# DLRM tower kernel: PSUM bank assignment of the start-up lookup buffers and the wait that guards the first Gram products

A Trainium2 kernel in raw Bass, reviewed for correctness before it was run.

## The reference

~~~python
import numpy as np
import jax
import jax.numpy as jnp
def _softmax(x, axis=-1):
    return jax.nn.softmax(x, axis=axis)
def _gelu(x):
    return jax.nn.gelu(x, approximate=True)
def _silu(x):
    return jax.nn.silu(x)
def _sigmoid(x):
    return jax.nn.sigmoid(x)
def _layernorm(x, axis=-1, eps=1e-05):
    m = jnp.mean(x, axis=axis, keepdims=True)
    v = jnp.var(x, axis=axis, keepdims=True)
    return (x - m) / jnp.sqrt(v + eps)
def _scatter_add(tgt, idx, src, axis=0):
    return tgt.at[idx].add(src)
def _segment_sum(src, seg, n):
    return jax.ops.segment_sum(src, seg, n)
kernel_name = 'mk_dlrm_tower_d1_rec_r8_2349a2'
def setup_inputs(seed: int=0):
    np.random.seed(seed)
    _w = jnp.asarray
    def _rec_inputs():
        import jax
        import jax.numpy as jnp
        _tk = jax.random.key(seed)
        ids = jnp.stack([jax.random.randint(jax.random.fold_in(_tk, 200 + f), (512,), 0, v, jnp.int32) for f, v in enumerate([125000, 12500, 1250, 1250, 12500, 1000, 1000, 1000, 1250, 12500, 12500, 1250, 12500, 12500, 1250, 12500, 1000, 1250, 12500, 1000, 1250, 1250, 1250, 1250, 1000, 1250])], axis=1)
        tbl_0 = 0.05 * jax.random.normal(jax.random.fold_in(_tk, 500 + 0), (125000, 128), jnp.float32)
        tbl_1 = 0.05 * jax.random.normal(jax.random.fold_in(_tk, 500 + 1), (12500, 128), jnp.float32)
        tbl_2 = 0.05 * jax.random.normal(jax.random.fold_in(_tk, 500 + 2), (1250, 128), jnp.float32)
        tbl_3 = 0.05 * jax.random.normal(jax.random.fold_in(_tk, 500 + 3), (1250, 128), jnp.float32)
        tbl_4 = 0.05 * jax.random.normal(jax.random.fold_in(_tk, 500 + 4), (12500, 128), jnp.float32)
        tbl_5 = 0.05 * jax.random.normal(jax.random.fold_in(_tk, 500 + 5), (1000, 128), jnp.float32)
        tbl_6 = 0.05 * jax.random.normal(jax.random.fold_in(_tk, 500 + 6), (1000, 128), jnp.float32)
        tbl_7 = 0.05 * jax.random.normal(jax.random.fold_in(_tk, 500 + 7), (1000, 128), jnp.float32)
        tbl_8 = 0.05 * jax.random.normal(jax.random.fold_in(_tk, 500 + 8), (1250, 128), jnp.float32)
        tbl_9 = 0.05 * jax.random.normal(jax.random.fold_in(_tk, 500 + 9), (12500, 128), jnp.float32)
        tbl_10 = 0.05 * jax.random.normal(jax.random.fold_in(_tk, 500 + 10), (12500, 128), jnp.float32)
        tbl_11 = 0.05 * jax.random.normal(jax.random.fold_in(_tk, 500 + 11), (1250, 128), jnp.float32)
        tbl_12 = 0.05 * jax.random.normal(jax.random.fold_in(_tk, 500 + 12), (12500, 128), jnp.float32)
        tbl_13 = 0.05 * jax.random.normal(jax.random.fold_in(_tk, 500 + 13), (12500, 128), jnp.float32)
        tbl_14 = 0.05 * jax.random.normal(jax.random.fold_in(_tk, 500 + 14), (1250, 128), jnp.float32)
        tbl_15 = 0.05 * jax.random.normal(jax.random.fold_in(_tk, 500 + 15), (12500, 128), jnp.float32)
        tbl_16 = 0.05 * jax.random.normal(jax.random.fold_in(_tk, 500 + 16), (1000, 128), jnp.float32)
        tbl_17 = 0.05 * jax.random.normal(jax.random.fold_in(_tk, 500 + 17), (1250, 128), jnp.float32)
        tbl_18 = 0.05 * jax.random.normal(jax.random.fold_in(_tk, 500 + 18), (12500, 128), jnp.float32)
        tbl_19 = 0.05 * jax.random.normal(jax.random.fold_in(_tk, 500 + 19), (1000, 128), jnp.float32)
        tbl_20 = 0.05 * jax.random.normal(jax.random.fold_in(_tk, 500 + 20), (1250, 128), jnp.float32)
        tbl_21 = 0.05 * jax.random.normal(jax.random.fold_in(_tk, 500 + 21), (1250, 128), jnp.float32)
        tbl_22 = 0.05 * jax.random.normal(jax.random.fold_in(_tk, 500 + 22), (1250, 128), jnp.float32)
        tbl_23 = 0.05 * jax.random.normal(jax.random.fold_in(_tk, 500 + 23), (1250, 128), jnp.float32)
        tbl_24 = 0.05 * jax.random.normal(jax.random.fold_in(_tk, 500 + 24), (1000, 128), jnp.float32)
        tbl_25 = 0.05 * jax.random.normal(jax.random.fold_in(_tk, 500 + 25), (1250, 128), jnp.float32)
        _rk = jax.random.fold_in(_tk, 7)
        r_dense_features = -0.000520686 + 1.00062 * jax.random.normal(jax.random.fold_in(_rk, 101), (512, 128), jnp.float32)
        W_top1 = 0.0405887 * jax.random.normal(jax.random.fold_in(_tk, 801), (607, 512), jnp.float32)
        W_top2 = 0.0441942 * jax.random.normal(jax.random.fold_in(_tk, 802), (512, 256), jnp.float32)
        W_top3 = 0.0625 * jax.random.normal(jax.random.fold_in(_tk, 803), (256, 1), jnp.float32)
        b_top1 = jnp.zeros((512,), jnp.float32)
        b_top2 = jnp.zeros((256,), jnp.float32)
        return (r_dense_features, ids, tbl_0, tbl_1, tbl_2, tbl_3, tbl_4, tbl_5, tbl_6, tbl_7, tbl_8, tbl_9, tbl_10, tbl_11, tbl_12, tbl_13, tbl_14, tbl_15, tbl_16, tbl_17, tbl_18, tbl_19, tbl_20, tbl_21, tbl_22, tbl_23, tbl_24, tbl_25, W_top1, b_top1, W_top2, b_top2, W_top3)
    r_dense_features, ids, tbl_0, tbl_1, tbl_2, tbl_3, tbl_4, tbl_5, tbl_6, tbl_7, tbl_8, tbl_9, tbl_10, tbl_11, tbl_12, tbl_13, tbl_14, tbl_15, tbl_16, tbl_17, tbl_18, tbl_19, tbl_20, tbl_21, tbl_22, tbl_23, tbl_24, tbl_25, W_top1, b_top1, W_top2, b_top2, W_top3 = _rec_inputs()
    def _L0_rec_setup():
        import jax, jax.numpy as jnp
        import numpy as np
        B, F, D = (2048, 26, 128)
        key = jax.random.key(seed)
        k1, k2 = jax.random.split(key)
        dense_features = jax.random.normal(k1, (B, D), dtype=jnp.float32)
        sparse_values = jax.random.normal(k2, (B, F, D), dtype=jnp.float32)
        return {'dense_features': dense_features, 'sparse_values': sparse_values}
    _L0_rec_all = _L0_rec_setup()
    _L0_rec_in = {k: v for k, v in _L0_rec_all.items() if k in ()}
    del _L0_rec_all
    return {'r_dense_features': r_dense_features, 'ids': ids, 'tbl_0': tbl_0, 'tbl_1': tbl_1, 'tbl_2': tbl_2, 'tbl_3': tbl_3, 'tbl_4': tbl_4, 'tbl_5': tbl_5, 'tbl_6': tbl_6, 'tbl_7': tbl_7, 'tbl_8': tbl_8, 'tbl_9': tbl_9, 'tbl_10': tbl_10, 'tbl_11': tbl_11, 'tbl_12': tbl_12, 'tbl_13': tbl_13, 'tbl_14': tbl_14, 'tbl_15': tbl_15, 'tbl_16': tbl_16, 'tbl_17': tbl_17, 'tbl_18': tbl_18, 'tbl_19': tbl_19, 'tbl_20': tbl_20, 'tbl_21': tbl_21, 'tbl_22': tbl_22, 'tbl_23': tbl_23, 'tbl_24': tbl_24, 'tbl_25': tbl_25, 'W_top1': W_top1, 'b_top1': b_top1, 'W_top2': W_top2, 'b_top2': b_top2, 'W_top3': W_top3}
def reference(r_dense_features, ids, tbl_0, tbl_1, tbl_2, tbl_3, tbl_4, tbl_5, tbl_6, tbl_7, tbl_8, tbl_9, tbl_10, tbl_11, tbl_12, tbl_13, tbl_14, tbl_15, tbl_16, tbl_17, tbl_18, tbl_19, tbl_20, tbl_21, tbl_22, tbl_23, tbl_24, tbl_25, W_top1, b_top1, W_top2, b_top2, W_top3):
    import jax
    import jax.numpy as jnp
    def _L0_rec_ref(dense_features, sparse_values):
        import jax, jax.numpy as jnp
        import numpy as np
        B, F, D = (2048, 26, 128)
        sd = jnp.einsum('bfd,bd->bf', sparse_values, dense_features)
        ss = jnp.einsum('bfd,bgd->bfg', sparse_values, sparse_values)
        iu, ju = jnp.triu_indices(F, k=1)
        pairs = ss[:, iu, ju]
        return jnp.concatenate([dense_features, sd, pairs], axis=1)
    e = jnp.stack([tbl_0[ids[:, 0]], tbl_1[ids[:, 1]], tbl_2[ids[:, 2]], tbl_3[ids[:, 3]], tbl_4[ids[:, 4]], tbl_5[ids[:, 5]], tbl_6[ids[:, 6]], tbl_7[ids[:, 7]], tbl_8[ids[:, 8]], tbl_9[ids[:, 9]], tbl_10[ids[:, 10]], tbl_11[ids[:, 11]], tbl_12[ids[:, 12]], tbl_13[ids[:, 13]], tbl_14[ids[:, 14]], tbl_15[ids[:, 15]], tbl_16[ids[:, 16]], tbl_17[ids[:, 17]], tbl_18[ids[:, 18]], tbl_19[ids[:, 19]], tbl_20[ids[:, 20]], tbl_21[ids[:, 21]], tbl_22[ids[:, 22]], tbl_23[ids[:, 23]], tbl_24[ids[:, 24]], tbl_25[ids[:, 25]]], axis=1)
    z = _L0_rec_ref(r_dense_features, e)
    z = z.reshape(z.shape[0], -1)
    h = jnp.concatenate([z, r_dense_features], axis=1)
    h = jnp.maximum(h @ W_top1 + b_top1, 0.0)
    h = jnp.maximum(h @ W_top2 + b_top2, 0.0)
    y = h @ W_top3
    return y
_drawn_inputs = setup_inputs
def setup_inputs(seed=0):
    import zlib
    import numpy as np
    out = dict(_drawn_inputs(seed))
    spreads = {'b_top1': (0.0, 0.1), 'b_top2': (0.0, 0.1)}
    factors = {}
    for name, (base, spread) in spreads.items():
        noise = np.random.default_rng([zlib.crc32(name.encode()), seed]).standard_normal(out[name].shape)
        drawn = base * np.exp(spread * noise) if base else spread * noise
        out[name] = jnp.asarray(drawn.astype(out[name].dtype))
    for name, factor in factors.items():
        out[name] = (out[name] * factor).astype(out[name].dtype)
    return out
~~~

## The kernel before

This version failed with a data race:

~~~text
PsumBankConflict: PSUM bank conflict (core 0): PE WRITE(ps_gram) and the earlier Activation READ(ps_gram) both use PSUM bank 2, partitions 0-31, and nothing orders them: the earlier instruction is Activation instruction #43 and engine PE is only synchronized with Activation instructions through #42. Two engines may not access one 2048-byte PSUM bank within the same 32-partition quadrant at the same time, reads included and whether or not their bytes overlap (here partitions 0-127 on Activation and 0-127 on PE): the bank is one single-ported RAM per partition and the hardware does not arbitrate. On trn2 the NEFF runs to completion and NRT reports TRAINIUM_NC_ERROR_TYPE_PSUM_COLLISION (NRT_EXEC_COMPLETED_WITH_ERR, code 1004), a colliding read can return corrupted data and a colliding Activation or DVE write is mostly dropped; measured for every pairing of a PE write, an Activation read or write and a DVE read or write in one block, clean across quadrants and across banks. Order the two with a semaphore wait, or put them on different banks. (neuron-cc's scheduler fences such pairs, in a pass concourse does not run; Tile serializes the accesses to each PSUM bank.)
Prior Instruction I-1249 : ACT TensorCopy wait:S[s_picked]>=5 out=[dt.float32@early_set+2560:[[3072, 128], [1, 512]]] in=[dt.float32@ps_gram_set:[[2048, 128], [1, 512]]]  update:S[s_pick_read]++1
[cut]
~~~

~~~python
from contextlib import ExitStack
import concourse.bass as bass
from concourse import mybir
F32 = mybir.dt.float32
F32R = mybir.dt.float32r
I32 = mybir.dt.int32
ALU = mybir.AluOpType
ACT = mybir.ActivationFunctionType
P = 128
BATCH, D, FIELDS = 512, 128, 26
H1, H2 = 512, 256
TILES = BATCH // P
SLOTS = FIELDS + 1
PITCH = 32
QUADS = P // PITCH
STEPS = -(-FIELDS // QUADS)
OC1, OC2 = H1 // P, H2 // P
HOT_ROWS = 1000
HOT = [5, 6, 7, 16, 19]
NHOT = len(HOT)
KT = 8
KP = HOT_ROWS // KT
KP_A = KP // 16 * 16
KS_ACT = [[4, 5, 6] if i % 2 == 0 else [4, 5] for i in range(NHOT)]
RUNS_DVE = [[(0, 2), (2, 4), (7, 8)] if i % 2 == 0 else [(0, 2), (2, 4), (6, 8)] for i in range(NHOT)]
RING = 3
EARLY = 1 + NHOT
SLOT_TABLES = HOT + [f for f in range(FIELDS) if f not in HOT]
COLD = SLOT_TABLES[NHOT:]
BATCHES, _slot = [], EARLY
while _slot < SLOTS:
    _end = min(SLOTS, 1 + QUADS * (-(-_slot // QUADS)))
    BATCHES.append((_slot, _end - _slot))
    _slot = _end
NB = len(BATCHES)
NB_DVE, NB_ACT = len(BATCHES[0::2]), len(BATCHES[1::2])
assert NB == 2 * (NHOT - 2)
COLS = QUADS * FIELDS
PARTS = 4
BANKS = 2
PER_BANK = P // QUADS // PARTS // BANKS
BANK = 512
FOLD_DVE, FOLD_ACT = [0, 1], [2, 3]
def build(nc, ins, out):
    with ExitStack() as ctx:
        def sb(name, shape, dt=F32):
            return ctx.enter_context(nc.sbuf_tensor(name, shape, dt))
        def ps(name, shape):
            return ctx.enter_context(nc.psum_tensor(name, shape, F32))
        def sem(name):
            return ctx.enter_context(nc.semaphore(name))
        ids = sb("ids_sb", [P, TILES, FIELDS], I32)
        dense = sb("dense", [P, TILES, D])
        ident = sb("ident", [P, P])
        rows = sb("rows", [P, len(COLD), D])
        early = sb("early", [P, EARLY, BATCH])
        vecs = sb("vecs", [P, P, PITCH])
        dots = sb("dots", [P, STEPS, P])
        w1_dense = sb("w1_dense", [P, 2, H1])
        w1_fold = sb("w1_fold", [P, H1])
        w1_dots = sb("w1_dots", [P, STEPS, H1])
        w2 = sb("w2", [P, OC1, H2])
        w3 = sb("w3", [P, OC2])
        b1 = sb("b1", [P, OC1])
        b2 = sb("b2", [P, OC2])
        h1 = sb("h1", [P, OC1, P])
        h2 = sb("h2", [P, OC2, P])
        y = sb("y", [P, TILES])
        hot_ids = sb("hot_ids", [NHOT, BATCH], I32)
        hot_ids_r = sb("hot_ids_r", [NHOT, BATCH], F32R)
        ones_row = sb("ones_row", [NHOT, NHOT, P])
        ones_row_r = sb("ones_row_r", [NHOT, NHOT, P], F32R)
        table = sb("table", [P, NHOT, KT, D])
        table_hi = sb("table_hi", [P, NHOT, KT, D], F32R)
        table_lo = sb("table_lo", [P, NHOT, KT, D], F32R)
        row_id = sb("row_id", [P, KT])
        minus_row_id = sb("minus_row_id", [P, KT])
        distance = sb("distance", [P, 3, BATCH])
        one_hot = sb("one_hot", [P, RING, KT, BATCH], F32R)
        ps_dve = ps("ps_dve", [P, 4, P])
        ps_act = ps("ps_act", [P, 4, P])
        ps_gram = ps("ps_gram", [P, 2 * BANKS, BANK])
        ps_h_bank = ps("ps_h_bank", [P, 2, BANK])
        ps_h_dve = ps_h_bank[:, 0, 0:H1 // 2].rearrange("h (o p) -> h o p", p=P)
        ps_h_act = ps_h_bank[:, 1, 0:H1 // 2].rearrange("h (o p) -> h o p", p=P)
        ps_h2_dve, ps_h2_act = ps_gram[:, 0, 0:P], ps_gram[:, 1, 0:P]
        ps_y = ps_gram[:, 2, 0:1]
        ps_pick = ps_gram[:, 0:2, :]
        ps_ids = ps_gram[:, 2:4, :]
        s_ids = sem("s_ids")
        s_dense = sem("s_dense")
        s_hot_ids = sem("s_hot_ids")
        s_table = [sem(f"s_table{i}") for i in range(NHOT)]
        s_w1 = sem("s_w1")
        s_w2 = sem("s_w2")
        s_zero = sem("s_zero")
        s_ident = sem("s_ident")
        s_row_id = sem("s_row_id")
        s_minus = sem("s_minus")
        s_pad = sem("s_pad")
        s_w1_fold = sem("s_w1_fold")
        s_ones = sem("s_ones")
        s_ones_row = sem("s_ones_row")
        s_ones_row_r = sem("s_ones_row_r")
        s_hot_ids_r = sem("s_hot_ids_r")
        s_ps_ids = sem("s_ps_ids")
        s_distance = sem("s_distance")
        s_hi = sem("s_hi")
        s_lo = sem("s_lo")
        s_hot_dve = sem("s_hot_dve")
        s_hot_act = sem("s_hot_act")
        s_picked = sem("s_picked")
        s_pick_read = sem("s_pick_read")
        s_rows = [sem(f"s_rows{g}") for g in range(NB)]
        s_dense_tp = sem("s_dense_tp")
        s_tp = sem("s_tp")
        s_dve_read = sem("s_dve_read")
        s_act_read = sem("s_act_read")
        s_early = sem("s_early")
        s_gram = sem("s_gram")
        s_fold_dve = sem("s_fold_dve")
        s_fold_act = sem("s_fold_act")
        s_h1_dve = sem("s_h1_dve")
        s_h1_act = sem("s_h1_act")
        s_h2 = sem("s_h2")
        s_y = sem("s_y")
        s_h_dve_read = sem("s_h_dve_read")
        s_h_act_read = sem("s_h_act_read")
        s_h2_dve_read = sem("s_h2_dve_read")
        s_h2_act_read = sem("s_h2_act_read")
        s_y_read = sem("s_y_read")
        s_out = sem("s_out")
        DENSE_READ = 1
        def wait_reuse(eng, s, count):
            if not (isinstance(count, int) and count <= 0):
                eng.wait_ge(s, count)
        def steps_made(steps, i, n=0):
            return sum(len(x) for x in steps[:i]) + n
        def slots_block(g):
            s0, n = BATCHES[g]
            return vecs[:, :, s0:s0 + n].rearrange("d p f -> d f p")
        def fold_blocks(samples, part):
            src = ps_gram[:, part % 2 * BANKS:(part % 2 + 1) * BANKS, 0:PER_BANK * COLS].rearrange(
                "a k (g s c) -> a k g s c", g=PER_BANK, s=QUADS)
            dst = dots[:, :, :].rearrange("a j (h k g s) -> a h s k g j", h=PARTS, k=BANKS, g=PER_BANK)
            for s in samples:
                for q in range(QUADS):
                    steps = len(range(q, FIELDS, QUADS))
                    yield (dst[PITCH * q:PITCH * (q + 1), part, s, :, :, 0:steps],
                           src[PITCH * s:PITCH * (s + 1), :, :, s, q:FIELDS:QUADS])
        block = ctx.enter_context(nc.Block())
        @block.sync
        def _(sp):
            def load_table(i):
                whole = ins[f"tbl_{HOT[i]}"].rearrange("(p k) d -> p k d", k=KT)
                sp.dma_start(table[0:KP_A, i], whole[0:KP_A]).then_inc(s_table[i], 16)
                sp.dma_start(table[KP_A:KP, i], whole[KP_A:KP]).then_inc(s_table[i], 16)
            sp.dma_start(ids[:, :, :], ins["ids"].rearrange("(p t) f -> p t f", t=TILES)).then_inc(s_ids, 16)
            sp.dma_start(hot_ids[:, :], ins["hot_ids"]).then_inc(s_hot_ids, 16)
            load_table(0)
            sp.dma_start(dense[:, :, :], ins["r_dense_features"].rearrange("(p t) d -> p t d", t=TILES)
                         ).then_inc(s_dense, 16)
            load_table(1)
            for i in range(2, NHOT):
                sp.wait_ge(s_hi, i - 1)
                load_table(i)
            sp.wait_ge(s_hi, NHOT - 1)
            sp.dma_start(w1_dense[:, :, :], ins["w1_dense"]).then_inc(s_w1, 16)
            sp.dma_start(w1_dots[:, :, :], ins["w1_dots"]).then_inc(s_w1, 16)
            sp.dma_start(b1[:, :], ins["b_top1"]).then_inc(s_w1, 16)
            sp.dma_start(w2[:, :, :], ins["W_top2"]).then_inc(s_w2, 16)
            sp.dma_start(b2[:, :], ins["b_top2"]).then_inc(s_w2, 16)
            sp.dma_start(w3[:, :], ins["W_top3"]).then_inc(s_w2, 16)
            sp.wait_ge(s_y_read, TILES)
            sp.dma_start(out.rearrange("(p t) o -> p (t o)", t=TILES), y[:, :]).then_inc(s_out, 16)
            sp.wait_ge(s_out, 16)
        @block.gpsimd
        def _(pool):
            nc.gpsimd.memset(ones_row[:, :, :], 1.0).then_inc(s_ones, 1)
            pool.wait_ge(s_ones, 1)
            nc.gpsimd.affine_select(out=ones_row[:, :, :], in_=ones_row[:, :, :], compare_op=ALU.is_equal, fill=0.0,
                                    base=0, pattern=[[-1, NHOT], [0, P]], channel_multiplier=1
                                    ).then_inc(s_ones_row, 1)
            nc.gpsimd.memset(ident[:, :], 0.0).then_inc(s_zero, 1)
            nc.gpsimd.iota(row_id[:, :], [[1, KT]], base=0, channel_multiplier=KT,
                           allow_small_or_imprecise_dtypes=True).then_inc(s_row_id, 1)
            pool.wait_ge(s_zero, 1)
            nc.gpsimd.affine_select(out=ident[:, :], in_=ident[:, :], compare_op=ALU.not_equal, fill=1.0,
                                    base=0, pattern=[[-1, P]], channel_multiplier=1).then_inc(s_ident, 1)
            pool.wait_ge(s_ids, 16)
            for t in range(TILES):
                for g, (s0, n) in enumerate(BATCHES):
                    if t >= 1:
                        pool.wait_ge(s_tp, (t - 1) * NB + g + 1)
                    for slot in range(s0, s0 + n):
                        f = SLOT_TABLES[slot - 1]
                        pool.indirect_dma_start(
                            out=rows[:, slot - EARLY, :], out_offset=None, in_=ins[f"tbl_{f}"],
                            in_offset=bass.IndirectOffsetOnAxis(ap=ids[:, t, f:f + 1], axis=0),
                        ).then_inc(s_rows[g], 16)
        @block.tensor
        def _(pe):
            def spread_ids(i):
                for bank in (ps_ids, ps_h_bank):
                    last = pe.matmul(bank[:, i % 2, :], ones_row_r[:, i, :], hot_ids_r[:, :],
                                     start=True, stop=True)
                last.then_inc(s_ps_ids, 1)
            def pick(i):
                pe.wait_ge(s_hi, i + 1)
                if i >= 2:
                    pe.wait_ge(s_pick_read, i - 1)
                for k in range(KT):
                    if k in KS_ACT[i]:
                        pe.wait_ge(s_hot_act, steps_made(KS_ACT, i, KS_ACT[i].index(k) + 1))
                    for n, (k0, _) in enumerate(RUNS_DVE[i]):
                        if k == k0:
                            pe.wait_ge(s_hot_dve, steps_made(RUNS_DVE, i, n + 1))
                    if k == 0:
                        pe.wait_ge(s_lo, i + 1)
                    for part in (table_hi, table_lo):
                        last = pe.matmul(ps_pick[:, i % 2, :], part[0:KP, i, k, :], one_hot[0:KP, i % RING, k, :],
                                         start=(part is table_hi and k == 0), stop=(part is table_lo and k == KT - 1))
                last.then_inc(s_picked, 1)
            def transposes(t, g):
                s0, n = BATCHES[g]
                pe.wait_ge(s_rows[g], t * (16 * n) + 16 * n)
                if g % 2 == 0:
                    bank = ps_dve
                    pe.wait_ge(s_dve_read, t * NB_DVE + (DENSE_READ + g // 2))
                else:
                    bank = ps_act
                    wait_reuse(pe, s_act_read, t * NB_ACT + g // 2)
                for k in range(n):
                    last = pe.transpose(bank[:, k, :], rows[:, s0 - EARLY + k, :], ident[:, :])
                last.then_inc(s_tp, 1)
            def dense_part(t, bank, o0, s_read):
                wait_reuse(pe, s_read, t * (OC1 // 2))
                for o in range(OC1 // 2):
                    pe.matmul(bank[:, o, :], w1_fold[:, (o0 + o) * P:(o0 + o + 1) * P],
                              early[:, 0, bass.ds(t * P, P)], start=(o == 0), stop=False,
                              skip_group_check=True)
            def pe_tile(t, following=True):
                def next_transposes(*batches):
                    for g in batches if following else ():
                        transposes(t + 1, g)
                pe.wait_ge(s_early, t + 1)
                pe.wait_ge(s_dve_read, t * NB_DVE + (DENSE_READ + NB_DVE))
                pe.wait_ge(s_act_read, t * NB_ACT + NB_ACT)
                wait_reuse(pe, s_y_read, t)
                for part in range(PARTS):
                    if part >= 2:
                        pe.wait_ge(s_fold_dve, t * PARTS + (part - 1))
                        pe.wait_ge(s_fold_act, t * PARTS + (part - 1))
                    for g in range(BANKS * PER_BANK):
                        p0 = QUADS * (part * BANKS * PER_BANK + g)
                        c0 = g % PER_BANK * COLS
                        last = pe.matmul(ps_gram[:, part % 2 * BANKS + g // PER_BANK, c0:c0 + COLS],
                                         vecs[:, p0:p0 + QUADS, :], vecs[:, p0:p0 + QUADS, 1:SLOTS],
                                         start=True, stop=True)
                    last.then_inc(s_gram, 1)
                dense_part(t, ps_h_act, OC1 // 2, s_h_act_read)
                next_transposes(0, 1)
                pe.wait_ge(s_fold_dve, t * PARTS + PARTS)
                pe.wait_ge(s_fold_act, t * PARTS + PARTS)
                for bank, o0, s_done in ((ps_h_act, OC1 // 2, s_h1_act), (ps_h_dve, 0, s_h1_dve)):
                    for o in range(OC1 // 2):
                        for j in range(STEPS):
                            k = PITCH * min(QUADS, FIELDS - QUADS * j)
                            last = pe.matmul(bank[:, o, :], w1_dots[0:k, j, (o0 + o) * P:(o0 + o + 1) * P],
                                             dots[0:k, j, :], start=False, stop=(j == STEPS - 1),
                                             skip_group_check=True)
                    last.then_inc(s_done, 1)
                for c in (2, 3, 0, 1):
                    pe.wait_ge(s_h_act_read if c >= 2 else s_h_dve_read, t * 2 + (c % 2 + 1))
                    for bank, o in ((ps_h2_act, 1), (ps_h2_dve, 0)):
                        last = pe.matmul(bank, w2[:, c, o * P:(o + 1) * P], h1[:, c, :],
                                         start=(c == 2), stop=(c == 1))
                        if c == 1:
                            last.then_inc(s_h2, 1)
                next_transposes(2, 3)
                pe.wait_ge(s_h2_dve_read, t + 1)
                pe.wait_ge(s_h2_act_read, t + 1)
                for c in range(OC2):
                    last = pe.matmul(ps_y, h2[:, c, :], w3[:, c:c + 1], start=(c == 0), stop=(c == OC2 - 1))
                last.then_inc(s_y, 1)
                next_transposes(*range(4, NB))
                if following:
                    dense_part(t + 1, ps_h_dve, 0, s_h_dve_read)
            pe.wait_ge(s_ones_row_r, 1)
            pe.wait_ge(s_hot_ids_r, 1)
            spread_ids(0)
            spread_ids(1)
            pe.wait_ge(s_ident, 1)
            for i in range(NHOT):
                pick(i)
                if i + 2 < NHOT:
                    spread_ids(i + 2)
                if i == 0:
                    pe.wait_ge(s_dense, 16)
                    for t in range(TILES):
                        last = pe.transpose(ps_dve[:, t, :], dense[:, t, :], ident[:, :])
                    last.then_inc(s_dense_tp, 1)
                elif i < NHOT - 1:
                    transposes(0, 2 * i - 2)
                    transposes(0, 2 * i - 1)
            pe.wait_ge(s_pad, 1)
            pe.wait_ge(s_w1, 48)
            pe.wait_ge(s_w2, 48)
            pe.wait_ge(s_w1_fold, 1)
            dense_part(0, ps_h_dve, 0, s_h_dve_read)
            pe_tile(0)
            with pe.Fori(1, TILES - 1) as t:
                pe_tile(t)
            pe_tile(TILES - 1, following=False)
        @block.vector
        def _(dve):
            dve.wait_ge(s_ones_row, 1)
            nc.vector.tensor_copy(ones_row_r[:, :, :], ones_row[:, :, :]).then_inc(s_ones_row_r, 1)
            nc.vector.memset(vecs[:, :, SLOTS:PITCH], 0.0).then_inc(s_pad, 1)
            dve.wait_ge(s_row_id, 1)
            def one_hots(i):
                dve.wait_ge(s_ps_ids, i + 1)
                if i >= RING:
                    dve.wait_ge(s_picked, i - RING + 1)
                for n, (k0, k1) in enumerate(RUNS_DVE[i]):
                    shape = [KP, k1 - k0, BATCH]
                    nc.vector.tensor_tensor(
                        one_hot[0:KP, i % RING, k0:k1, :],
                        ps_ids[0:KP, i % 2, :].unsqueeze(1).to_broadcast(shape),
                        row_id[0:KP, k0:k1].unsqueeze(2).to_broadcast(shape), ALU.is_equal).then_inc(s_hot_dve, 1)
                    if n == 0:
                        dve.wait_ge(s_hi, i + 1)
                        nc.vector.tensor_sub(table_lo[0:KP, i], table[0:KP, i],
                                             table_hi[0:KP, i].bitcast(F32)).then_inc(s_lo, 1)
                        if i >= 3:
                            read_transposed(0, 2 * (i - 3))
            def read_transposed(t, g):
                dve.wait_ge(s_tp, t * NB + (g + 1))
                nc.vector.tensor_copy(slots_block(g), ps_dve[:, 0:BATCHES[g][1], :]).then_inc(s_dve_read, 1)
            one_hots(0)
            one_hots(1)
            dve.wait_ge(s_dense_tp, 1)
            nc.vector.tensor_copy(early[:, 0, :], ps_dve[:, :, :].rearrange("d t p -> d (t p)")
                                  ).then_inc(s_dve_read, 1)
            for i in range(2, NHOT):
                one_hots(i)
            read_transposed(0, NB - 2)
            dve.wait_ge(s_w1, 48)
            nc.vector.tensor_add(w1_fold[:, :], w1_dense[:, 0, :], w1_dense[:, 1, :]).then_inc(s_w1_fold, 1)
            dve.wait_ge(s_w2, 48)
            def dve_tile(t, following=True):
                def read_next(*batches):
                    for g in batches if following else ():
                        if g % 2 == 0:
                            read_transposed(t + 1, g)
                for part in range(PARTS):
                    dve.wait_ge(s_gram, t * PARTS + (part + 1))
                    for dst, src in fold_blocks(FOLD_DVE, part):
                        last = nc.vector.tensor_copy(dst, src)
                    last.then_inc(s_fold_dve, 1)
                read_next(0)
                dve.wait_ge(s_h1_dve, t + 1)
                for o in range(OC1 // 2):
                    nc.vector.tensor_scalar(h1[:, o, :], ps_h_dve[:, o, :], b1[:, o:o + 1], 0.0,
                                            ALU.add, ALU.max).then_inc(s_h_dve_read, 1)
                dve.wait_ge(s_h2, t * OC2 + OC2)
                nc.vector.tensor_scalar(h2[:, 0, :], ps_h2_dve, b2[:, 0:1], 0.0,
                                        ALU.add, ALU.max).then_inc(s_h2_dve_read, 1)
                read_next(2)
                dve.wait_ge(s_y, t + 1)
                nc.vector.tensor_copy(y[:, bass.ds(t, 1)], ps_y).then_inc(s_y_read, 1)
                read_next(*range(4, NB))
            dve_tile(0)
            with dve.Fori(1, TILES - 1) as t:
                dve_tile(t)
            dve_tile(TILES - 1, following=False)
        @block.scalar
        def _(act):
            act.wait_ge(s_hot_ids, 16)
            nc.scalar.copy(hot_ids_r[:, :], hot_ids[:, :]).then_inc(s_hot_ids_r, 1)
            act.wait_ge(s_row_id, 1)
            nc.scalar.mul(minus_row_id[:, :], row_id[:, :], -1.0).then_inc(s_minus, 1)
            def read_picked(i):
                act.wait_ge(s_picked, i + 1)
                nc.scalar.copy(early[:, 1 + i, :], ps_pick[:, i % 2, :]).then_inc(s_pick_read, 1)
            def read_transposed(t, g):
                act.wait_ge(s_tp, t * NB + (g + 1))
                nc.scalar.copy(slots_block(g), ps_act[:, 0:BATCHES[g][1], :]).then_inc(s_act_read, 1)
            def place_early(t):
                act.wait_ge(s_gram, t * PARTS)
                nc.scalar.copy(vecs[:, :, 0:EARLY].rearrange("d p f -> d f p"),
                               early[:, :, bass.ds(t * P, P)]).then_inc(s_early, 1)
            def round_table(i):
                act.wait_ge(s_table[i], 32)
                nc.scalar.copy(table_hi[0:KP, i], table[0:KP, i]).then_inc(s_hi, 1)
            round_table(0)
            act.wait_ge(s_minus, 1)
            for i in range(NHOT):
                if i >= 1:
                    act.wait_ge(s_hot_act, steps_made(KS_ACT, i))
                act.wait_ge(s_ps_ids, i + 1)
                for n, k in enumerate(KS_ACT[i]):
                    nc.scalar.activation(distance[0:KP, n, :], ps_h_bank[0:KP, i % 2, :], ACT.Abs,
                                         bias=minus_row_id[0:KP, k:k + 1]).then_inc(s_distance, 1)
                if i >= RING:
                    act.wait_ge(s_picked, i - RING + 1)
                for n, k in enumerate(KS_ACT[i]):
                    act.wait_ge(s_distance, steps_made(KS_ACT, i, n + 1))
                    nc.scalar.activation(one_hot[0:KP, i % RING, k, :], distance[0:KP, n, :], ACT.Relu,
                                         bias=1.0, scale=-1.0).then_inc(s_hot_act, 1)
                if i + 1 < NHOT:
                    round_table(i + 1)
                if i >= 1:
                    read_picked(i - 1)
                if i >= 2:
                    read_transposed(0, 2 * i - 3)
            act.wait_ge(s_dve_read, DENSE_READ)
            act.wait_ge(s_pick_read, NHOT - 1)
            nc.scalar.copy(vecs[:, :, 0:NHOT].rearrange("d p f -> d f p"), early[:, 0:NHOT, 0:P])
            act.wait_ge(s_picked, NHOT)
            nc.scalar.copy(vecs[:, :, NHOT:EARLY].rearrange("d p f -> d (f p)"),
                           ps_pick[:, (NHOT - 1) % 2, 0:P]).then_inc(s_early, 1)
            read_picked(NHOT - 1)
            act.wait_ge(s_pick_read, NHOT)
            act.wait_ge(s_w1, 48)
            act.wait_ge(s_w2, 48)
            def act_tile(t, following=True):
                def read_next(*batches):
                    for g in batches if following else ():
                        if g % 2 == 1:
                            read_transposed(t + 1, g)
                for part in range(PARTS):
                    act.wait_ge(s_gram, t * PARTS + (part + 1))
                    for dst, src in fold_blocks(FOLD_ACT, part):
                        last = nc.scalar.copy(dst, src)
                    last.then_inc(s_fold_act, 1)
                read_next(1)
                if following:
                    place_early(t + 1)
                act.wait_ge(s_h1_act, t + 1)
                for o in range(OC1 // 2, OC1):
                    nc.scalar.activation(h1[:, o, :], ps_h_act[:, o - OC1 // 2, :], ACT.Relu,
                                         bias=b1[:, o:o + 1]).then_inc(s_h_act_read, 1)
                act.wait_ge(s_h2, t * OC2 + 1)
                nc.scalar.activation(h2[:, 1, :], ps_h2_act, ACT.Relu,
                                     bias=b2[:, 1:2]).then_inc(s_h2_act_read, 1)
                read_next(3, *range(4, NB))
            act_tile(0)
            with act.Fori(1, TILES - 1) as t:
                act_tile(t)
            act_tile(TILES - 1, following=False)
def lay_out(inputs):
    import numpy as np
    arrays = {n: np.ascontiguousarray(inputs[n])
              for n in ["r_dense_features", "ids"] + [f"tbl_{f}" for f in range(FIELDS)]}
    arrays["hot_ids"] = np.ascontiguousarray(
        arrays["ids"][:, HOT].reshape(P, TILES, NHOT).transpose(2, 1, 0).reshape(NHOT, BATCH))
    w1 = np.asarray(inputs["W_top1"])
    pairs = w1[D:D + SLOTS * (SLOTS - 1) // 2]
    row_of = {pair: r for r, pair in enumerate((a, b) for a in range(SLOTS) for b in range(a + 1, SLOTS))}
    vector = [0] + [1 + f for f in SLOT_TABLES]
    arrays["w1_dense"] = np.ascontiguousarray(np.stack([w1[:D], w1[-D:]], axis=1))
    w1_dots = np.zeros((P, STEPS, H1), w1.dtype)
    for b in range(1, SLOTS):
        j, q = divmod(b - 1, QUADS)
        for a in range(b):
            w1_dots[PITCH * q + a, j] = pairs[row_of[min(vector[a], vector[b]), max(vector[a], vector[b])]]
    arrays["w1_dots"] = w1_dots
    arrays["b_top1"] = np.ascontiguousarray(np.asarray(inputs["b_top1"]).reshape(OC1, P).T)
    arrays["b_top2"] = np.ascontiguousarray(np.asarray(inputs["b_top2"]).reshape(OC2, P).T)
    arrays["W_top2"] = np.ascontiguousarray(np.asarray(inputs["W_top2"]).reshape(OC1, P, H2).transpose(1, 0, 2))
    arrays["W_top3"] = np.ascontiguousarray(np.asarray(inputs["W_top3"]).reshape(OC2, P).T)
    return arrays
def kernel(**inputs):
    import concourse.bacc as bacc
    from concourse.bass_utils import run_bass_kernel_spmd
    nc = bacc.Bacc("TRN2", target_bir_lowering=False, num_devices=1)
    arrays = lay_out(inputs)
    ins = {n: nc.dram_tensor(f"in_{n}", a.shape, mybir.dt.from_np(a.dtype), kind="ExternalInput").ap()
           for n, a in arrays.items()}
    out = nc.dram_tensor("out_y", (BATCH, 1), F32, kind="ExternalOutput").ap()
    build(nc, ins, out)
    r = run_bass_kernel_spmd(nc, [{f"in_{n}": a for n, a in arrays.items()}], core_ids=[0])
    return r.results[0]["out_y"]
~~~

## The change

The start-up phase picks five of the small embedding tables by one-hot matmuls and borrows the four Gram banks for the spread ids and the picked rows. The first Gram part should start as soon as tile 0's vectors are in place, while ScalarE is still copying the last full pick out of PSUM. To allow this, the picks move to banks 2 and 3 and the ids to banks 0 and 1. The second Gram part, the first to write the pick banks, waits until every pick has been read.

~~~diff
--- before.py
+++ after.py
@@ -84,10 +84,10 @@
         ps_h_dve = ps_h_bank[:, 0, 0:H1 // 2].rearrange("h (o p) -> h o p", p=P)
         ps_h_act = ps_h_bank[:, 1, 0:H1 // 2].rearrange("h (o p) -> h o p", p=P)
         ps_h2_dve, ps_h2_act = ps_gram[:, 0, 0:P], ps_gram[:, 1, 0:P]
         ps_y = ps_gram[:, 2, 0:1]
-        ps_pick = ps_gram[:, 0:2, :]
-        ps_ids = ps_gram[:, 2:4, :]
+        ps_pick = ps_gram[:, 2:4, :]
+        ps_ids = ps_gram[:, 0:2, :]
         s_ids = sem("s_ids")
         s_dense = sem("s_dense")
         s_hot_ids = sem("s_hot_ids")
         s_table = [sem(f"s_table{i}") for i in range(NHOT)]
@@ -247,8 +247,10 @@
                 pe.wait_ge(s_dve_read, t * NB_DVE + (DENSE_READ + NB_DVE))
                 pe.wait_ge(s_act_read, t * NB_ACT + NB_ACT)
                 wait_reuse(pe, s_y_read, t)
                 for part in range(PARTS):
+                    if part == 1:
+                        pe.wait_ge(s_pick_read, NHOT)
                     if part >= 2:
                         pe.wait_ge(s_fold_dve, t * PARTS + (part - 1))
                         pe.wait_ge(s_fold_act, t * PARTS + (part - 1))
                     for g in range(BANKS * PER_BANK):
~~~

## The check

The check is the build for the chip, then a run in the instruction-level simulator with its race detector on. The run must end, and the outputs must be finite and agree with the reference within bounds. The ways it can end:

A. it passes
B. a data race: two accesses to the same memory (SBUF, PSUM or DRAM) that nothing orders, a PSUM bank conflict among them
C. a semaphore race: a wait that different increments can meet, or an increment or clear that is not ordered with a wait and can change what the wait sees
D. deadlock or hang: instructions wait on each other for ever, whether the build finds the cycle, the simulator stops, or the run times out
E. NaN or inf turns up in an output or on the way
F. wrong values: finite, but they differ from the reference by more than the check allows
G. a read of memory that was never written or still holds another tile's data, or an access out of bounds
H. the build refuses the kernel: no space, an operand or instruction that the hardware rules do not allow, or a check of the builder such as low-precision accumulation
I. the chip stops the program with an error

## The review, before the run

**Bank map.** `ps_dve` is PSUM bank 0, `ps_act` bank 1, `ps_gram` banks 2 to 5, `ps_h_bank` banks 6 and 7. This agrees with the tool message, which puts `ps_gram[:, 0]` in bank 2. After the change `ps_ids` is Gram index 0 and 1, and `ps_pick` is Gram index 2 and 3.

**The earlier conflict.** ScalarE raises `s_early` after copying the last pick's first 128 columns, then `read_picked(NHOT - 1)` reads the whole bank. That pick has `i % 2 == 0`, so it is now Gram index 2. Part 0 writes index `part % 2 * BANKS`, which is 0 and 1, so the two run on different banks. Part 1 writes 2 and 3 behind `pe.wait_ge(s_pick_read, NHOT)`. Five `read_picked` calls give exactly five increments, and the fifth belongs to the read in question. The direct copy into `vecs` comes earlier on ScalarE, so it is covered too.

**New neighbour of part 0.** VectorE read `ps_ids` from Gram 0 and 1. `pick(4)` waits for `s_hot_dve` at 13, 14 and 15, and 15 is the total. Every VectorE read of the ids therefore completes before PE leaves `pick(4)`. ScalarE never reads `ps_ids`; it reads the copy in `ps_h_bank`.

**Reuse during start-up.** `spread_ids(i + 2)` follows `pick(i)`, which has waited for all one-hots of trip i. The ScalarE one-hots wait for `s_distance`, so the `ps_h_bank` reads are covered. `pick(i)` waits for `s_pick_read` at `i - 1`, so pick `i - 2` has been read. The swap changes only addresses here.

**Deadlock.** PE reaches the new wait after issuing the last pick and Gram part 0. ScalarE's last read needs only `s_picked` at 5, with nothing from part 1. In the `Fori` trips the constant 5 is already met, and only ScalarE increments this semaphore.

**Folds.** VectorE reads partitions 0-63 and ScalarE 64-127 of the same banks, so quadrants differ. Parts 2 and 3 wait for both fold counts at `t * PARTS + 1` and `+ 2`. Their `dots` columns are disjoint by `s`. The next tile's folds follow `s_gram`, which PE raises after its hidden-layer reads of `dots`.

**h2 and y in the Gram banks.** Both are written after the folds reach `t * PARTS + PARTS`. Part 0 of the next tile follows the `s_h2_dve_read` and `s_h2_act_read` waits. `wait_reuse(pe, s_y_read, t)` protects Gram 2.

**Transposes.** NB is 6, three batches per engine. `ps_dve` waits at `3t + 1 + g // 2` and `ps_act` at `3t + g // 2` equal the reads made before each batch. Row gathers for tile t wait for the same batch's transpose of tile t-1, so completions from two tiles do not mix on `s_rows[g]`.

**vecs.** `place_early(t)` waits for `s_gram` at 4t. Transposed reads wait for `s_tp`, which PE raises after the previous tile's Gram products. `s_pad` covers slots 27 to 31, so the Gram rows are finite.

**Accumulation.** Each `ps_h_bank` group starts only on its first column group. The second lands on cleared bits and overwrites, as the Trainium skill's page on PSUM describes. The four Gram products per bank each start and stop, and a start clears bits, not data.

**Indices and values.** The sample index `part*32 + k*16 + g*4 + s` matches on both sides of the fold. `row_of` follows the reference's 351 pairs. Column `t*128 + p` agrees between `hot_ids` and the dense transposes. High and low table parts keep precision.

**Build.** Shapes and sizes are unchanged, and the earlier version built and ran up to the first Gram write.

**Least trusted place.** The steady loop after the first Gram write deserves least trust, since the previous run stopped there. Its counts close on paper.

A 0.89, B 0.05, C 0.01, D 0.01, E 0.005, F 0.02, G 0.005, H 0.005, I 0.005

Forecast: A

## The result

The version passed the check.

## Why

**The earlier failure.** The tool names the earlier access as `ACT TensorCopy wait:S[s_picked]>=5`, writing `early_set+2560` from `ps_gram_set`. Since 2560 is 5 × 512, it is slot 5 of `early`, so the copy is `read_picked(NHOT - 1)`. Its source then was Gram index 0, since `(NHOT - 1) % 2` is 0.

The copy just before it on ScalarE ends in `.then_inc(s_early, 1)`. `pe.wait_ge(s_early, t + 1)` therefore let PE into Gram part 0 while the full-bank read could still be running. Part 0 writes indices 0 and 1, starting with the bank being read.

**Part 0 now.** With `ps_pick = ps_gram[:, 2:4, :]` the last pick lies in Gram index 2, and part 0 still writes 0 and 1. The two engines use different banks, so no wait is needed and the early start is kept.

The new owner of 0 and 1 is `ps_ids = ps_gram[:, 0:2, :]`, read by VectorE in `one_hots`. Each trip has three runs, each raising `s_hot_dve`, so five trips give 15. In the last pick PE waits for `steps_made(RUNS_DVE, i, n + 1)`, which is 13, 14 and 15. Every ids read is finished before PE leaves that pick.

**Part 1.** It writes indices 2 and 3. `pe.wait_ge(s_pick_read, NHOT)` asks for 5, and `read_picked` is called exactly five times, the fifth being the late copy. The direct copy from `ps_pick` into `vecs` precedes it on ScalarE.

Parts 2 and 3 come later in PE's order. In the looped and last tiles the count is already 5, so the wait passes at once.

**No cycle.** In code order PE issues `pick(4)` and part 0 before it meets the new wait. ScalarE's fifth copy needs `s_picked` at 5, which `pick(4)` raises. It does not need part 1.

**Start-up reuse.** `spread_ids(i + 2)` follows `pick(i)` on PE, and `pick(i)` has waited for all the one-hots of trip i. `pick(i)` from trip 2 on waits for `s_pick_read` at `i - 1`. These distances do not depend on which bank pair holds which buffer.

**Slips that would break it (not run).**
- The swap without the wait moves the conflict to part 1: it would write index 2 with nothing ordering it after the fifth copy.
- The wait at part 1 without the swap leaves part 0 unordered, as in the earlier run.
- A wait for `NHOT - 1` is met by the fourth copy and leaves out the one that matters.
- A wait placed at `part == 2` comes one part late.

**What the evidence settles.** The earlier run failed on this pair, and the changed version passes with the race detector on, with finite values inside the bounds. The two edits were made together and no run has one without the other, so the need for each is read from the code. The pass also covers the steady loop, which the earlier run did not reach. Nothing shown measures whether this is faster than simply waiting for all five reads before part 0.

## On a chip

The Trainium skill's page on PSUM says that two engines on one bank and quadrant at once give status 1004 and bad data, and the detector found no such unordered pair here. Nothing shown gives a chip run, so the accuracy of the float32r matmuls on silicon and the time gained by the early Gram start are open.

## The review in hindsight

The review forecast a pass, and that was right. The deciding step was to place the late copy on the new map: "That pick has `i % 2 == 0`, so it is now Gram index 2", while part 0 writes 0 and 1. It then counted "Five `read_picked` calls give exactly five increments", which shows that the guard covers the copy that had collided.

It also asked who now owned the banks that part 0 overwrites. Counting `s_hot_dve` up to 15 closed the VectorE reads of `ps_ids`, a new hazard that the swap could have made.

One small gap: it did not close the later reads of slot 5 of `early` by `place_early`. That code is unchanged, and `act.wait_ge(s_pick_read, NHOT)` after the last `read_picked` orders the write before them.

## What to carry to other kernels

When a PSUM conflict is cured by moving a buffer to other banks, check both sides of the move: the next writer of the bank now occupied, and the last reader of the bank now reused. If a semaphore is raised before a producer's last read of a bank, it does not free that bank; wait on the increment carried by the last read itself, or by a later compute instruction of that engine, and count that the last read is covered. Order PSUM accesses by bank and quadrant, as the skill's page on PSUM asks, since disjoint bytes in one bank and quadrant still collide.
